# A change to a kernel

A Trainium2 kernel in raw Bass. Each change is traced through the code before it is run; then its result is given, and at the end why.

## The inputs

The reference program's inputs, by name, type and shape:

~~~text
x: float32 [128, 128, 256]
adj: float32 [128, 128, 128]
L0_gnn_W: float32 [256, 512]
L1_gnn_W_qk: float32 [128, 256]
L1_gnn_W_v: float32 [256, 256]
L2_gnn_W1: float32 [256, 256]
L2_gnn_b1: float32 [256]
L2_gnn_W2: float32 [256, 256]
L2_gnn_b2: float32 [256]
L2_gnn_W3: float32 [256, 256]
L2_gnn_b3: float32 [256]
L3_gnn_Wv: float32 [256, 256]
L3_gnn_bv: float32 [256]
L3_gnn_aw: float32 [512, 1]
L3_gnn_ab: float32 [1]
L3_gnn_Wk: float32 [3, 256, 256]
L3_gnn_bk: float32 [3, 256]
~~~

## The kernel

This version passes the check below. Parts that the changes do not touch are left out, as marked.

~~~python
from contextlib import ExitStack
import concourse.bass as bass
from concourse import mybir
F32 = mybir.dt.float32
F32R = mybir.dt.float32r
ALU = mybir.AluOpType
ACT = mybir.ActivationFunctionType
AX_X = mybir.AxisListType.X
P = 128
BANKS = 8
LAYERNORM_EPS = 1e-5
DEGREE_EPS = 1e-6
ROW_SUM_EPS = 1e-12
LEAKY_SLOPE = 0.2
# ... lines 15 to 30 stand in the diff
def build(nc, x, adj, adj_t, w0_t, wqk_t, wv_t, w1, w2, w3, b12, b3, att_w, att_b, att_vec, att_c, wk, bk, out):
    graphs, nodes, feat = x.shape
    att = wqk_t.shape[1] // 2
    hops = wk.shape[0]
# ... lines 35 to 37 left out
    fc = feat // P
    x_d = x.rearrange("(j g) n d -> j n g d", g=2)
    adj_d = adj.rearrange("(j g) n m -> j n g m", g=2)
    adj_t_d = adj_t.rearrange("(j g) m n -> j m g n", g=2)
    out_d = out.rearrange("(j g) n d -> j n g d", g=2)
    with ExitStack() as ctx:
        def sb(name, shape, dt=F32):
            return ctx.enter_context(nc.sbuf_tensor(name, shape, dt))
        def pair_buf(name, shape, dt=F32):
            return [sb(f"{name}_p{p}", shape, dt) for p in range(2)]
        def split_buf(name, shape):
            return [(sb(f"{name}_hi_p{p}", shape, F32R), sb(f"{name}_lo_p{p}", shape, F32R)) for p in range(2)]
# ... lines 50 to 65 stand in the diff
        att_b_row = sb("att_b_row", [P, feat])
        att_cols_w = sb("att_cols_w", [P, fc, 2])
        x0 = pair_buf("x0", [P, 2, feat])
        x1 = pair_buf("x1", [P, 2, feat])
# ... lines 70 to 76 stand in the diff
        var_eps = [pair_buf(f"var_eps{l}", [P, 2]) for l in range(4)]
        rstd = [pair_buf(f"rstd{l}", [P, 2]) for l in range(4)]
        z = [pair_buf(f"z{l}", [P, 2, feat]) for l in range(4)]
        hT_a = split_buf("hT_a", [P, 2, fc, P])
        hT_b = split_buf("hT_b", [P, 2, fc, P])
# ... lines 82 to 90 stand in the diff
        deg_inv = pair_buf("deg_inv", [P, 2])
# ... lines 92 to 99 stand in the diff
        exp_bias = pair_buf("exp_bias", [2, 1])
        prob = pair_buf("prob", [2, P])
        prob_sum = pair_buf("prob_sum", [2, 1])
# ... lines 103 to 108 stand in the diff
        att_col = pair_buf("att_col", [P, 2, 2])
        pair_score = pair_buf("pair_score", [P, 2, P])
        leaky = pair_buf("leaky", [P, 2, P])
        expo = pair_buf("expo", [P, 2, P])
        alpha = pair_buf("alpha", [P, 2, P])
        row_sum = pair_buf("row_sum", [P, 2])
        row_inv = pair_buf("row_inv", [P, 2])
# ... lines 116 to 122 stand in the diff
        def each(names):
# ... lines 124 to 135 stand in the diff
        small_landed = sem("small_landed")
        w_hi, w_lo = sem("w_hi"), sem("w_lo")
        const_made = sem("const_made")
        att_made = sem("att_made")
        bias_made = sem("bias_made")
        def active(phase, t):
            return not isinstance(t, int) or 0 <= t - PHASE_LAG[phase] < groups
        def run(eng, steps, order, between=None):
# ... lines 144 to 153 left out
                one(t)
            for t in range(groups, groups + warm - 1):
# ... lines 156 to 165 stand in the diff
        @block.sync
        def _(sp):
            def load(name, dst, src, reader, n, p):
                if before(n) is not None:
                    sp.wait_ge(reader, before(n))
                sp.dma_start(dst[p][:], src[n - 1]).then_inc(landed[name][p], 16)
# ... lines 172 to 180 stand in the diff
                sp.wait_ge(got["y"], n)
                sp.dma_start(out_d[n - 1], y[p][:]).then_inc(landed["out"][p], 16)
# ... lines 183 to 225 left out
        def _(pool):
            nc.gpsimd.memset(ident[:], 0.0).then_inc(const_made, 1)
            pool.wait_ge(const_made, 1)
            nc.gpsimd.affine_select(out=ident[:], in_=ident[:], compare_op=ALU.not_equal, fill=1.0, base=0,
# ... lines 230 to 310 stand in the diff
            size = 1
            for d in dims:
# ... lines 313 to 320 left out
        def _(act):
            def weights(phase):
# ... lines 323 to 344 stand in the diff
                    act.wait_ge(got["prob_n"], before(n))
                nc.scalar.activation(prob[p][:], view("logit_row", p, P)[0:2, :], ACT.Exp, bias=exp_bias[p][:, 0:1],
                                     scale=float(att) ** -0.5, accum_out=prob_sum[p][:, 0:1]).then_inc(got["prob"], 1)
            def hidden(step, layer):
# ... lines 349 to 362 stand in the diff
                v = view("att_rows", p, 2, P)
                if before(n) is not None:
                    act.wait_ge(got["leaky"], before(n))
# ... lines 366 to 376 left out
            run(act, {
                "adj_norm": take_hi("adj_norm", adjT_n, ACT.Copy, 2, P),
# ... lines 379 to 393 stand in the diff
            }, ORDER, lambda t: weights("BC"[t]) if t < 2 else None)
        @block.vector
        def _(dve):
            def weights(phase):
# ... lines 398 to 404 stand in the diff
                    for i in range(1, hops):
                        other = bias_hops[:, 0, :] if i == 1 else bias_diff[:]
                        if i > 1:
# ... lines 408 to 416 stand in the diff
                dve.wait_ge(small_landed, 16 * SMALL_LOADS)
                for c in range(fc):
# ... lines 419 to 428 left out
            def moments(l, src, n, p):
# ... lines 430 to 434 left out
                    dve.wait_ge(got[f"z{l}"], before(n))
                dve.nop(nofuse=True)
# ... lines 437 to 444 stand in the diff
                dve.wait_ge(landed["adj_a"][p], landed_count(n, p))
                nc.vector.reduce_sum(deg[p][:], adj_a[p][:], AX_X).then_inc(got["deg"], 1)
                dve.wait_ge(got["deg"], n)
# ... lines 448 to 456 stand in the diff
                    dve.wait_ge(hi[step], n)
                    nc.vector.tensor_tensor(l[:], view(step, p, *dims), h[:].bitcast(F32),
                                            ALU.subtract).then_inc(read[step], 1)
                return do
            def take_relu_lo(step, halves):
                def do(t, n, p):
                    h, l = halves[p]
                    dve.wait_ge(hi[step], n)
                    b = bank_of[step, p][:]
                    nc.vector.scalar_tensor_tensor(l[:].rearrange("p a b c -> p (a b c)"), b, 0.0,
                                                   h[:].bitcast(F32).rearrange("p a b c -> p (a b c)"), ALU.max,
                                                   ALU.subtract).then_inc(read[step], 1)
# ... lines 469 to 494 stand in the diff
                dve.wait_ge(mm["logit_row"], n)
                nc.vector.reduce_max(logit_max[p][:], view("logit_row", p, P)[0:2, :],
                                     AX_X).then_inc(got["logit_max"], 1)
                dve.wait_ge(got["logit_max"], n)
                if before(n) is not None:
# ... lines 500 to 506 stand in the diff
                if before(n) is not None:
                    dve.wait_ge(mm["prob_col"], before(n))
                nc.vector.tensor_scalar(prob_n[p][:], prob[p][:], prob_inv[p][:, 0:1], None,
# ... lines 510 to 548 stand in the diff
                    dve.wait_ge(got["expo"], before(n))
                s = pair_score[p][:]
                nc.vector.scalar_tensor_tensor(leaky[p][:], s, LEAKY_SLOPE, s, ALU.mult,
                                               ALU.max).then_inc(got["leaky"], 1)
# ... lines 553 to 589 stand in the diff
        def _(pe):
            def free_bank(t, step, p):
# ... lines 592 to 603 left out
            def product(out_ap, left, right, start=True, stop=True):
                (lh, ll), (rh, rl) = left, right
                nc.tensor.matmul(out_ap, lh, rl, start=start, stop=False, skip_group_check=True)
                nc.tensor.matmul(out_ap, ll, rh, start=False, stop=False, skip_group_check=True)
                return nc.tensor.matmul(out_ap, lh, rh, start=False, stop=stop, skip_group_check=True)
            def pick(halves, *index):
                return tuple(h[(slice(None), *index)] for h in halves)
            def turn(step, l):
                def do(t, n, p):
                    free_bank(t, step, p)
                    pe.wait_ge(got[f"z{l}"], n)
                    v = view(step, p, 2, fc, P)
                    for g in range(2):
                        for c in range(fc):
                            last = nc.tensor.transpose(v[:, g, c, :], z[l][p][:, g, c * P:(c + 1) * P], ident[:])
                    last.then_inc(mm[step], 1)
                return do
            def turn_rows(step, src, ready):
                def do(t, n, p):
                    free_bank(t, step, p)
                    pe.wait_ge(got[ready], n)
                    v = view(step, p, 2, P)
                    for g in range(2):
                        last = nc.tensor.transpose(v[:, g, :], src[p][:, g, :], ident[:])
                    last.then_inc(mm[step], 1)
                return do
            def project(step, actT, ready, w, cols):
                def do(t, n, p):
                    free_bank(t, step, p)
                    pe.wait_ge(ready, n)
                    v = view(step, p, 2, cols)
                    for g in range(2):
                        for c in range(fc):
                            last = product(v[:, g, :], pick(actT[p], g, c), pick(w, c), start=c == 0,
# ... lines 638 to 643 stand in the diff
                    pe.wait_ge(ready, n)
                    v = view(step, p, 2, feat)
# ... lines 646 to 665 left out
            def spread(step, nodesT, moved, cols, ready):
                def do(t, n, p):
                    free_bank(t, step, p)
                    for r in ready:
                        pe.wait_ge(r, n)
                    v = view(step, p, 2, cols)
                    for g in range(2):
                        last = product(v[:, g, :], pick(nodesT[p], g), pick(moved[p], g))
                    last.then_inc(mm[step], 1)
                return do
            def spread_hidden(step, ready):
# ... lines 677 to 690 stand in the diff
                nc.tensor.matmul(view("logit_row", p, P)[0:2, :], logit[p][:], ident[:], start=True,
                                 stop=True).then_inc(mm["logit_row"], 1)
            def prob_column(t, n, p):
                free_bank(t, "prob_col", p)
                pe.wait_ge(got["prob_n"], n)
                nc.tensor.matmul(view("prob_col", p, 2), prob_n[p][:], ident[0:2, 0:2], start=True,
# ... lines 697 to 703 stand in the diff
                last.then_inc(mm["att_rows"], 1)
            pe.wait_ge(const_made, 3)
            pe.wait_ge(w_lo, W_OF_PHASE["A"][1])
            run(pe, {
                "adj_norm": turn_rows("adj_norm", adj_n, "adj_n"),
                "turn0": turn("turn0", 0),
                "sage_y": project("sage_y", hT_a, read["turn0"], w_agg, feat),
# ... lines 711 to 735 stand in the diff
_OUT = (128, 128, 256)
def kernel(**inputs):
# ... lines 738 to 761 left out
~~~

## The check

Each version is built for the chip and then run in the instruction-level simulator with its race detector on. The run must end, and the outputs must be finite and agree with the reference within bounds. A version can fail by a data race, a semaphore race, a deadlock, NaN or inf, wrong values, a read of memory that it has not written, or a refusal by the build. The simulator fills memory that was never written with NaN and refuses most reads of bytes that still belong to an earlier tile. The race detector takes semaphore waits and drains, with what follows from them, as order. Queue order serves between TensorE's matmuls and transposes, except in the row-tile case below; on another engine it does not order a compute instruction's write after an earlier compute instruction's read, whatever the distance. It also counts as data races, when nothing orders them, two engines on one PSUM bank and 32-partition quadrant, reads included; two matmuls from different row tiles of one tiling mode into one bank and quadrant; and two Pool instructions in which different Q7 cores both read or both write the same 16 partitions, the cores being counted from each operand's start partition. A wait on an engine's compute instruction covers its earlier compute instructions. Most reads of SBUF or PSUM bytes last written under another tensor's name are refused, padding included.

## Change 1, to the kernel above

~~~diff
--- before.py
+++ after.py
@@ -15,16 +15,19 @@
 SMALL_LOADS = 7
 PHASE_LAG = {"A": 0, "B": 1, "C": 2}
 PLACES = [
-    ("A", "norm0", 0.0), ("A", "adj_norm", 1.0), ("A", "turn0", 4.0), ("A", "sage_y", 7.0), ("A", "sage", 10.0),
-    ("A", "norm1", 12.0), ("A", "turn1", 17.0), ("A", "qk", 20.0), ("A", "adj_k", 23.0), ("A", "logit_row", 26.0),
-    ("A", "softmax", 27.0), ("A", "value", 28.0), ("A", "prob_col", 31.0),
-    ("B", "norm2", 1.5), ("B", "turn2", 6.0), ("B", "sup1", 9.0), ("B", "hid1", 13.0), ("B", "sup2", 17.0),
-    ("B", "hid2", 21.0), ("B", "sup3", 25.0), ("B", "gcn", 29.0),
-    ("C", "norm3", -1.0), ("C", "turn3", 3.0), ("C", "att_cols", 5.0), ("C", "diff_y", 7.0), ("C", "att_rows", 8.5),
-    ("C", "leaky", 10.0), ("C", "alpha", 11.5), ("C", "trans", 15.0), ("C", "diff_z", 18.0), ("C", "diffuse", 23.0),
+    ("A", "norm0", 0.0), ("A", "scale0", 1.5), ("A", "adj_norm", 3.0), ("A", "turn0", 4.0), ("A", "sage_y", 7.0),
+    ("A", "sage", 10.0), ("A", "norm1", 12.0), ("A", "scale1", 14.0), ("A", "turn1", 15.5), ("A", "qkv0", 18.0),
+    ("A", "qkv1", 19.0), ("A", "adj_k", 22.0), ("A", "logit_row", 24.0), ("A", "softmax", 25.0), ("A", "quotient", 26.0),
+    ("A", "prob_col", 28.0),
+    ("B", "norm2", 1.5), ("B", "scale2", 3.0), ("B", "turn2", 6.0), ("B", "sup1", 9.0), ("B", "hid1", 12.0),
+    ("B", "sup2", 16.5), ("B", "hid2", 19.5), ("B", "sup3", 24.0), ("B", "gcn", 28.0),
+    ("C", "norm3", -1.0), ("C", "scale3", 0.5), ("C", "turn3", 2.0), ("C", "diff_y0", 5.0), ("C", "diff_y1", 6.0),
+    ("C", "att_rows", 8.5), ("C", "leaky", 10.0), ("C", "alpha", 11.5), ("C", "trans", 14.0), ("C", "diff_z", 17.0),
+    ("C", "diffuse", 22.0),
 ]
 PAIR_SHIFT = 3.0
-NO_PRODUCTS = ("norm0", "norm1", "norm2", "norm3", "softmax", "leaky", "alpha")
+NO_PRODUCTS = ("norm0", "norm1", "norm2", "norm3", "scale0", "scale1", "scale2", "scale3", "softmax", "quotient",
+               "leaky", "alpha")
 ORDER = [(phase, step, p) for _, phase, step, p in
          sorted((at + PAIR_SHIFT * p, phase, step, p) for phase, step, at in PLACES for p in range(2))]
 PE_ORDER = [x for x in ORDER if x[1] not in NO_PRODUCTS]
@@ -50,16 +53,16 @@
         def weight(name, cols):
             return sb(f"{name}_hi", [P, fc, cols], F32R), sb(f"{name}_lo", [P, fc, cols], F32R)
         w_self, w_agg = weight("w_self", feat), weight("w_agg", feat)
-        w_qk, w_val = weight("w_qk", 2 * att), weight("w_val", feat)
+        w_qkv = weight("w_qkv", 2 * att + feat)
         w_gcn = [weight(f"w_gcn{i}", feat) for i in range(3)]
-        w_hop = [weight(f"w_hop{i}", feat) for i in range(hops)]
-        w_att = weight("w_att", 2)
+        w_hop = [weight(f"w_hop{i}", feat + 2 * (i == hops - 1)) for i in range(hops)]
         ident = sb("ident", [P, P])
         minus_half = sb("minus_half", [P, 2])
         bias_hid = sb("bias_hid", [P, 2, fc])
         bias_gcn = sb("bias_gcn", [P, feat])
         bias_hops = sb("bias_hops", [P, hops, feat])
         bias_diff = sb("bias_diff", [P, feat])
+        minus_bias_diff = sb("minus_bias_diff", [P, feat])
         att_bias = sb("att_bias", [P, 4])
         att_stage = sb("att_stage", [P, fc, feat])
         att_rows_w = sb("att_rows_w", [P, 2, feat])
@@ -70,7 +73,8 @@
         x2 = pair_buf("x2", [P, 2, feat])
         x3 = pair_buf("x3", [P, 2, feat])
         x2_bias = pair_buf("x2_bias", [P, 2, feat])
-        x3_kept = pair_buf("x3_kept", [P, 2, feat])
+        x3_bias = pair_buf("x3_bias", [P, 2, feat])
+        floored = pair_buf("floored", [P, 2, feat])
         y = pair_buf("y", [P, 2, feat])
         stats = [pair_buf(f"stats{l}", [P, 2, 6]) for l in range(4)]
         mean_var = [pair_buf(f"mean_var{l}", [P, 2, 2]) for l in range(4)]
@@ -82,9 +86,8 @@
         hT_c = split_buf("hT_c", [P, 2, fc, P])
         adj_a = pair_buf("adj_a", [P, 2, P])
         adj_c = pair_buf("adj_c", [P, 2, P])
-        adjT_a_in = pair_buf("adjT_a_in", [P, 2, P])
+        adjT_a = pair_buf("adjT_a", [P, 2, P])
         adjT_b_in = pair_buf("adjT_b_in", [P, 2, P])
-        adjT_a = split_buf("adjT_a", [P, 2, P])
         adjT_b = split_buf("adjT_b", [P, 2, P])
         deg = pair_buf("deg", [P, 2])
         deg_floor = pair_buf("deg_floor", [P, 2])
@@ -92,8 +95,7 @@
         adj_n = pair_buf("adj_n", [P, 2, P])
         adjT_n = split_buf("adjT_n", [P, 2, P])
         sage_y = split_buf("sage_y", [P, 2, feat])
-        q = pair_buf("q", [P, 2, att])
-        key = split_buf("key", [P, 2, att])
+        qkv = pair_buf("qkv", [P, 2, 2 * att + feat])
         qk_prod = pair_buf("qk_prod", [P, 2, att])
         logit = pair_buf("logit", [P, 2])
         logit_max = pair_buf("logit_max", [2, 1])
@@ -103,6 +105,7 @@
         prob_inv = pair_buf("prob_inv", [2, 1])
         prob_n = pair_buf("prob_n", [2, P])
         prob_col = pair_buf("prob_col", [P, 2])
+        sup_whole = pair_buf("sup_whole", [P, 2, feat])
         sup = split_buf("sup", [P, 2, feat])
         hid = pair_buf("hid", [P, fc, 2, P])
         hidT = split_buf("hidT", [P, fc, 2, P])
@@ -116,7 +119,7 @@
         trans = pair_buf("trans", [P, 2, P])
         transT = split_buf("transT", [P, 2, P])
         diff = split_buf("diff", [P, 2, feat])
-        stage = [*x2_bias, *z[2], *y, *x3_kept, *z[3]]
+        stage = [*x2_bias, *z[2], *y, *x3_bias, *z[3]]
         bank = [ctx.enter_context(nc.psum_tensor(f"bank{i}", [P, 512], F32)) for i in range(BANKS)]
         def sem(name):
             return ctx.enter_context(nc.semaphore(name))
@@ -124,12 +127,12 @@
             return {name: sem(name) for name in names.split()}
         mm = {s: sem(f"{s}_mm") for _, s, _ in PLACES if s not in NO_PRODUCTS}
         hi = {s: sem(f"{s}_hi") for s in
-              "adj_norm turn0 sage_y turn1 qk turn2 sup1 hid1 sup2 hid2 sup3 turn3 diff_y trans diff_z".split()}
+              "adj_norm turn0 sage_y turn1 turn2 hid1 hid2 sup3 turn3 diff_y0 diff_y1 trans diff_z".split()}
         read = {s: sem(f"{s}_read") for s in mm}
         got = each("stats0 stats1 stats2 stats3 moments0 moments1 moments2 moments3 var_eps0 var_eps1 var_eps2 "
-                   "var_eps3 rstd0 rstd1 rstd2 rstd3 z0 z1 z2 z3 deg deg_floor deg_inv adj_n adjT_a_hi adjT_a "
-                   "adjT_b_hi adjT_b q logit_max exp_bias prob prob_inv prob_n prob_col x2 x2_bias x3_kept "
-                   "hid1_half hid2_half leaky expo alpha row_inv trans diff_sum y")
+                   "var_eps3 rstd0 rstd1 rstd2 rstd3 z0 z1 z2 z3 deg deg_floor deg_inv adj_n "
+                   "adjT_b_hi adjT_b logit_max exp_bias prob prob_inv prob_n x2_bias x3_bias att_cols prob_col "
+                   "hid1_split hid2_split leaky expo alpha row_inv trans y")
         landed = {name: [sem(f"{name}_landed_p{p}") for p in range(2)]
                   for name in "x0 adj_a adjT_a adjT_b adj_c out".split()}
         w_landed = [sem(f"w_landed{i}") for i in range(10)]
@@ -156,10 +159,16 @@
                 one(t)
         def before(n):
             return None if isinstance(n, int) and n <= 2 else n - 2
+        def landed_count(n, p):
+            return (n + (1 - p)) // 2 * 16 if isinstance(n, int) else (n + (1 - p)) * 8
         block = ctx.enter_context(nc.Block())
+        def part(halves, a, b):
+            return tuple(h[:, :, a:b] for h in halves)
+        w_att = part(w_hop[hops - 1], feat, feat + 2)
         w_sources = [
-            (w0_t[feat:2 * feat, :], w_agg), (w0_t[0:feat, :], w_self), (wqk_t, w_qk), (wv_t, w_val),
-            (w1, w_gcn[0]), (w2, w_gcn[1]), (w3, w_gcn[2]), (wk[2], w_hop[2]), (wk[1], w_hop[1]), (wk[0], w_hop[0]),
+            (w0_t[feat:2 * feat, :], w_agg), (w0_t[0:feat, :], w_self), (wqk_t, part(w_qkv, 0, 2 * att)),
+            (wv_t, part(w_qkv, 2 * att, 2 * att + feat)), (w1, w_gcn[0]), (w2, w_gcn[1]), (w3, w_gcn[2]),
+            (wk[2], part(w_hop[2], 0, feat)), (wk[1], w_hop[1]), (wk[0], w_hop[0]),
         ]
         W_OF_PHASE = {"A": (0, 4), "B": (4, 7), "C": (7, 10)}
         W_ATT = 11
@@ -172,9 +181,9 @@
             def first_loads(t, n, p):
                 load("adj_a", adj_a, adj_d, got["adj_n"], n, p)
                 load("x0", x0, x_d, read["sage"], n, p)
-                load("adjT_a", adjT_a_in, adj_t_d, got["adjT_a"], n, p)
+                load("adjT_a", adjT_a, adj_t_d, mm["adj_k"], n, p)
             def gcn_load(t, n, p):
-                load("adjT_b", adjT_b_in, adj_t_d, got["adjT_b"], n, p)
+                load("adjT_b", adjT_b_in, adj_t_d, mm["gcn"], n, p)
             def diffusion_load(t, n, p):
                 load("adj_c", adj_c, adj_d, got["alpha"], n, p)
             def store(t, n, p):
@@ -230,81 +239,42 @@
                                     pattern=[[-1, P]], channel_multiplier=1).then_inc(const_made, 1)
             nc.gpsimd.memset(minus_half[:], -0.5).then_inc(const_made, 1)
             pool.wait_ge(const_made, 3)
-            def normalize(l, src, transposed, n, p):
-                pool.wait_ge(got[f"moments{l}"], n)
-                pool.nop(nofuse=True)
-                nc.gpsimd.tensor_scalar(var_eps[l][p][:], mean_var[l][p][:, :, 1], LAYERNORM_EPS, None,
-                                        ALU.add).then_inc(got[f"var_eps{l}"], 1)
-                pool.wait_ge(got[f"var_eps{l}"], n)
-                nc.gpsimd.tensor_tensor(rstd[l][p][:], var_eps[l][p][:], minus_half[:],
-                                        ALU.pow).then_inc(got[f"rstd{l}"], 1)
-                pool.wait_ge(got[f"rstd{l}"], n)
-                if before(n) is not None:
-                    pool.wait_ge(mm[transposed], before(n))
-                pool.nop(nofuse=True)
-                for g in range(2):
-                    last = nc.gpsimd.tensor_scalar(z[l][p][:, g, :], src[p][:, g, :], mean_var[l][p][:, g, 0:1],
-                                                   rstd[l][p][:, g:g + 1], ALU.subtract, ALU.mult)
-                last.then_inc(got[f"z{l}"], 1)
-            def split_adj(name, src, halves, last_user, n, p):
-                pool.wait_ge(landed[name][p], ((n + (1 - p)) // 2) * 16 if isinstance(n, int) else (n + (1 - p)) * 8)
-                if before(n) is not None:
-                    pool.wait_ge(last_user, before(n))
-                h, l = halves[p]
-                pool.nop(nofuse=True)
-                nc.gpsimd.tensor_copy(h[:], src[p][:]).then_inc(got[f"{name}_hi"], 1)
-                pool.wait_ge(got[f"{name}_hi"], n)
-                nc.gpsimd.tensor_tensor(l[:], src[p][:], h[:].bitcast(F32), ALU.subtract).then_inc(got[name], 1)
-            def norm0(t, n, p):
-                normalize(0, x0, "turn0", n, p)
-                pool.wait_ge(got["deg_inv"], n)
-                if before(n) is not None:
-                    pool.wait_ge(mm["adj_norm"], before(n))
-                pool.nop(nofuse=True)
-                for g in range(2):
-                    last = nc.gpsimd.tensor_scalar(adj_n[p][:, g, :], adj_a[p][:, g, :], deg_inv[p][:, g:g + 1], None,
-                                                   ALU.mult)
-                last.then_inc(got["adj_n"], 1)
-            def norm1(t, n, p):
-                normalize(1, x1, "turn1", n, p)
-                split_adj("adjT_a", adjT_a_in, adjT_a, mm["adj_k"], n, p)
-            def norm2(t, n, p):
-                normalize(2, x2, "turn2", n, p)
+            def inverse_deviation(l):
+                def do(t, n, p):
+                    pool.wait_ge(got[f"moments{l}"], n)
+                    pool.nop(nofuse=True)
+                    nc.gpsimd.tensor_scalar(var_eps[l][p][:], mean_var[l][p][:, :, 1], LAYERNORM_EPS, None,
+                                            ALU.add).then_inc(got[f"var_eps{l}"], 1)
+                    pool.wait_ge(got[f"var_eps{l}"], n)
+                    nc.gpsimd.tensor_tensor(rstd[l][p][:], var_eps[l][p][:], minus_half[:],
+                                            ALU.pow).then_inc(got[f"rstd{l}"], 1)
+                return do
+            def gcn_side(t, n, p):
+                pool.wait_ge(read["prob_col"], n)
                 if before(n) is not None:
                     pool.wait_ge(read["gcn"], before(n))
                 if isinstance(n, int) and n == 1:
                     pool.wait_ge(small_landed, 16 * SMALL_LOADS)
                 nc.gpsimd.tensor_tensor(x2_bias[p][:], x2[p][:], bias_gcn[:].unsqueeze(1).to_broadcast([P, 2, feat]),
                                         ALU.add).then_inc(got["x2_bias"], 1)
-            def turn2(t, n, p):
-                split_adj("adjT_b", adjT_b_in, adjT_b, mm["gcn"], n, p)
-            def norm3(t, n, p):
-                normalize(3, x3, "turn3", n, p)
-                if before(n) is not None:
-                    pool.wait_ge(got["y"], before(n))
-                pool.nop(nofuse=True)
-                nc.gpsimd.tensor_copy(x3_kept[p][:], x3[p][:]).then_inc(got["x3_kept"], 1)
-            def split_hidden(step):
-                def do(t, n, p):
-                    pool.wait_ge(read[step], n)
-                    h, l = hidT[p]
-                    pool.nop(nofuse=True)
-                    nc.gpsimd.tensor_copy(h[:], hid[p][:]).then_inc(hi[step], 1)
-                    pool.wait_ge(hi[step], n)
-                    nc.gpsimd.tensor_tensor(l[:], hid[p][:], h[:].bitcast(F32),
-                                            ALU.subtract).then_inc(got[f"{step}_half"], 1)
-                return do
-            def alpha_rows(t, n, p):
-                pool.wait_ge(got["row_inv"], n)
-                if before(n) is not None:
-                    pool.wait_ge(mm["trans"], before(n))
-                pool.nop(nofuse=True)
-                for g in range(2):
-                    last = nc.gpsimd.tensor_scalar(trans[p][:, g, :], alpha[p][:, g, :], row_inv[p][:, g:g + 1], None,
-                                                   ALU.mult)
-                last.then_inc(got["trans"], 1)
-            run(pool, {"norm0": norm0, "norm1": norm1, "norm2": norm2, "turn2": turn2, "norm3": norm3,
-                       "hid1": split_hidden("hid1"), "hid2": split_hidden("hid2"), "alpha": alpha_rows}, ORDER)
+                pool.wait_ge(got["adjT_b_hi"], n)
+                h, l = adjT_b[p]
+                nc.gpsimd.tensor_tensor(l[:], adjT_b_in[p][:], h[:].bitcast(F32), ALU.subtract).then_inc(got["adjT_b"], 1)
+            def diffusion_side(t, n, p):
+                pool.wait_ge(read["gcn"], n)
+                if isinstance(n, int) and n == 1:
+                    pool.wait_ge(bias_made, hops)
+                nc.gpsimd.tensor_tensor(x3_bias[p][:], x3[p][:], bias_diff[:].unsqueeze(1).to_broadcast([P, 2, feat]),
+                                        ALU.add).then_inc(got["x3_bias"], 1)
+            def finish(t, n, p):
+                pool.wait_ge(got["x3_bias"], n)
+                if before(n) is not None:
+                    pool.wait_ge(landed["out"][p], landed_count(n, p) - 16)
+                pool.wait_ge(read["diffuse"], n)
+                nc.gpsimd.tensor_tensor(y[p][:], floored[p][:], x3_bias[p][:], ALU.add).then_inc(got["y"], 1)
+            run(pool, {"norm0": inverse_deviation(0), "norm1": inverse_deviation(1), "norm2": inverse_deviation(2),
+                       "norm3": inverse_deviation(3), "turn2": gcn_side, "turn3": diffusion_side,
+                       "diffuse": finish}, ORDER)
         bank_of = {(step, p): bank[i % BANKS] for i, (_, step, p) in enumerate(PE_ORDER)}
         assert len(PE_ORDER) % BANKS == 0
         def view(step, p, *dims):
@@ -323,22 +293,35 @@
                 for i in range(*W_OF_PHASE[phase]):
                     half = w_sources[i][1][0]
                     act.wait_ge(w_landed[i], 16)
-                    nc.scalar.activation(half[:], stage[i][:, :, 0:half.shape[2]], ACT.Copy).then_inc(w_hi, 1)
+                    nc.scalar.activation(half[:, :, :], stage[i][:, :, 0:half.shape[2]], ACT.Copy).then_inc(w_hi, 1)
                 if phase == "C":
                     act.wait_ge(att_made, 4)
-                    nc.scalar.activation(w_att[0][:], att_cols_w[:], ACT.Copy).then_inc(w_hi, 1)
+                    nc.scalar.activation(w_att[0], att_cols_w[:], ACT.Copy).then_inc(w_hi, 1)
             def take_hi(step, halves, func, *dims):
                 def do(t, n, p):
                     act.wait_ge(mm[step], n)
                     nc.scalar.activation(halves[p][0][:], view(step, p, *dims), func).then_inc(hi[step], 1)
                 return do
-            def qk(t, n, p):
-                act.wait_ge(mm["qk"], n)
-                v = view("qk", p, 2, 2 * att)
-                nc.scalar.activation(key[p][0][:], v[:, :, att:2 * att], ACT.Copy).then_inc(hi["qk"], 1)
-                if before(n) is not None:
-                    act.wait_ge(read["adj_k"], before(n))
-                nc.scalar.activation(q[p][:], v[:, :, 0:att], ACT.Copy).then_inc(got["q"], 1)
+            def take_whole(step):
+                def do(t, n, p):
+                    act.wait_ge(mm[step], n)
+                    nc.scalar.activation(sup_whole[p][:], view(step, p, 2, feat), ACT.Copy).then_inc(read[step], 1)
+                return do
+            def take_qkv(step, g):
+                def do(t, n, p):
+                    act.wait_ge(mm[step], n)
+                    if before(n) is not None:
+                        act.wait_ge(read["prob_col"], before(n))
+                    nc.scalar.activation(qkv[p][:, g, :], view(step, p, 2 * att + feat), ACT.Copy).then_inc(read[step], 1)
+                return do
+            def take_hi_graph(step, g):
+                def do(t, n, p):
+                    act.wait_ge(mm[step], n)
+                    nc.scalar.activation(diff[p][0][:, g, :], view(step, p, feat), ACT.Copy).then_inc(hi[step], 1)
+                return do
+            def adj_hi(t, n, p):
+                act.wait_ge(landed["adjT_b"][p], landed_count(n, p))
+                nc.scalar.activation(adjT_b[p][0][:], adjT_b_in[p][:], ACT.Copy).then_inc(got["adjT_b_hi"], 1)
             def softmax(t, n, p):
                 act.wait_ge(got["exp_bias"], n)
                 if before(n) is not None:
@@ -349,14 +332,16 @@
                 def do(t, n, p):
                     act.wait_ge(mm[step], n)
                     if step == "hid2":
-                        act.wait_ge(got["hid1_half"], n)
+                        act.wait_ge(got["hid1_split"], n)
                     elif before(n) is not None:
-                        act.wait_ge(got["hid2_half"], before(n))
+                        act.wait_ge(got["hid2_split"], before(n))
                     v = view(step, p, fc, 2, P)
                     for c in range(fc):
                         last = nc.scalar.activation(hid[p][:, c], v[:, c], ACT.Relu,
                                                     bias=bias_hid[:, layer, c:c + 1])
                     last.then_inc(read[step], 1)
+                    act.wait_ge(read[step], n)
+                    nc.scalar.activation(hidT[p][0][:], hid[p][:], ACT.Copy).then_inc(hi[step], 1)
                 return do
             def att_rows(t, n, p):
                 act.wait_ge(mm["att_rows"], n)
@@ -379,15 +364,15 @@
                 "turn0": take_hi("turn0", hT_a, ACT.Relu, 2, fc, P),
                 "sage_y": take_hi("sage_y", sage_y, ACT.Copy, 2, feat),
                 "turn1": take_hi("turn1", hT_a, ACT.Relu, 2, fc, P),
-                "qk": qk, "softmax": softmax,
-                "turn2": take_hi("turn2", hT_b, ACT.Relu, 2, fc, P),
-                "sup1": take_hi("sup1", sup, ACT.Copy, 2, feat),
+                "qkv0": take_qkv("qkv0", 0), "qkv1": take_qkv("qkv1", 1), "softmax": softmax,
+                "norm2": adj_hi, "turn2": take_hi("turn2", hT_b, ACT.Relu, 2, fc, P),
+                "sup1": take_whole("sup1"),
                 "hid1": hidden("hid1", 0),
-                "sup2": take_hi("sup2", sup, ACT.Copy, 2, feat),
+                "sup2": take_whole("sup2"),
                 "hid2": hidden("hid2", 1),
                 "sup3": take_hi("sup3", sup, ACT.Copy, 2, feat),
                 "turn3": take_hi("turn3", hT_c, ACT.Relu, 2, fc, P),
-                "diff_y": take_hi("diff_y", diff, ACT.Copy, 2, feat),
+                "diff_y0": take_hi_graph("diff_y0", 0), "diff_y1": take_hi_graph("diff_y1", 1),
                 "att_rows": att_rows, "leaky": exponent,
                 "trans": take_hi("trans", transT, ACT.Copy, 2, P),
                 "diff_z": take_hi("diff_z", diff, ACT.Copy, 2, feat),
@@ -398,7 +383,7 @@
                 for i in range(*W_OF_PHASE[phase]):
                     h, l = w_sources[i][1]
                     dve.wait_ge(w_hi, i + 1)
-                    nc.vector.tensor_tensor(l[:], stage[i][:, :, 0:h.shape[2]], h[:].bitcast(F32),
+                    nc.vector.tensor_tensor(l[:, :, :], stage[i][:, :, 0:h.shape[2]], h[:, :, :].bitcast(F32),
                                             ALU.subtract).then_inc(w_lo, 1)
                 if phase == "B":
                     attention_weights()
@@ -408,9 +393,12 @@
                             dve.wait_ge(bias_made, i - 1)
                         nc.vector.tensor_tensor(bias_diff[:], other, bias_hops[:, i, :],
                                                 ALU.add).then_inc(bias_made, 1)
+                    dve.wait_ge(bias_made, hops - 1)
+                    nc.vector.tensor_scalar(minus_bias_diff[:], bias_diff[:], -1.0, None,
+                                            ALU.mult).then_inc(bias_made, 1)
                 if phase == "C":
                     dve.wait_ge(w_hi, W_ATT)
-                    nc.vector.tensor_tensor(w_att[1][:], att_cols_w[:], w_att[0][:].bitcast(F32),
+                    nc.vector.tensor_tensor(w_att[1], att_cols_w[:], w_att[0].bitcast(F32),
                                             ALU.subtract).then_inc(w_lo, 1)
             def attention_weights():
                 junk = leaky[0][:].rearrange("p g m -> p (g m)")
@@ -437,8 +425,16 @@
                 for g in range(2):
                     last = nc.vector.bn_aggr(mean_var[l][p][:, g, :], stats[l][p][:, g, :])
                 last.then_inc(got[f"moments{l}"], 1)
-            def landed_count(n, p):
-                return (n + (1 - p)) // 2 * 16 if isinstance(n, int) else (n + (1 - p)) * 8
+            def scale(l, src):
+                def do(t, n, p):
+                    dve.wait_ge(got[f"rstd{l}"], n)
+                    if before(n) is not None:
+                        dve.wait_ge(mm[f"turn{l}"], before(n))
+                    for g in range(2):
+                        last = nc.vector.tensor_scalar(z[l][p][:, g, :], src[p][:, g, :], mean_var[l][p][:, g, 0:1],
+                                                       rstd[l][p][:, g:g + 1], ALU.subtract, ALU.mult)
+                    last.then_inc(got[f"z{l}"], 1)
+                return do
             def norm0(t, n, p):
                 dve.wait_ge(landed["x0"][p], landed_count(n, p))
                 moments(0, x0, n, p)
@@ -448,9 +444,14 @@
                 nc.vector.tensor_scalar(deg_floor[p][:], deg[p][:], DEGREE_EPS, None,
                                         ALU.max).then_inc(got["deg_floor"], 1)
                 dve.wait_ge(got["deg_floor"], n)
-                if before(n) is not None:
-                    dve.wait_ge(got["adj_n"], before(n))
                 nc.vector.reciprocal(deg_inv[p][:], deg_floor[p][:]).then_inc(got["deg_inv"], 1)
+                dve.wait_ge(got["deg_inv"], n)
+                if before(n) is not None:
+                    dve.wait_ge(mm["adj_norm"], before(n))
+                for g in range(2):
+                    last = nc.vector.tensor_scalar(adj_n[p][:, g, :], adj_a[p][:, g, :], deg_inv[p][:, g:g + 1], None,
+                                                   ALU.mult)
+                last.then_inc(got["adj_n"], 1)
             def take_lo(step, halves, *dims):
                 def do(t, n, p):
                     h, l = halves[p]
@@ -469,26 +470,18 @@
                 return do
             def sage(t, n, p):
                 dve.wait_ge(mm["sage"], n)
-                if before(n) is not None:
-                    dve.wait_ge(read["value"], before(n))
-                    dve.wait_ge(got["z1"], before(n))
                 nc.vector.scalar_tensor_tensor(x1[p][:], view("sage", p, 2, feat), 0.0, x0[p][:], ALU.max,
                                                ALU.add).then_inc(read["sage"], 1)
             def norm1(t, n, p):
                 dve.wait_ge(read["sage"], n)
                 moments(1, x1, n, p)
-            def qk(t, n, p):
-                dve.wait_ge(hi["qk"], n)
-                dve.wait_ge(got["q"], n)
-                nc.vector.tensor_tensor(key[p][1][:], view("qk", p, 2, 2 * att)[:, :, att:2 * att],
-                                        key[p][0][:].bitcast(F32), ALU.subtract).then_inc(read["qk"], 1)
             def adj_k(t, n, p):
                 dve.wait_ge(mm["adj_k"], n)
                 if before(n) is not None:
                     dve.wait_ge(mm["logit_row"], before(n))
                 v = view("adj_k", p, 2, att)
                 for g in range(2):
-                    last = nc.vector.tensor_tensor_reduce(qk_prod[p][:, g, :], v[:, g, :], q[p][:, g, :], 1.0, 0.0,
+                    last = nc.vector.tensor_tensor_reduce(qk_prod[p][:, g, :], v[:, g, :], qkv[p][:, g, 0:att], 1.0, 0.0,
                                                           ALU.mult, ALU.add, logit[p][:, g:g + 1])
                 last.then_inc(read["adj_k"], 1)
             def logit_row(t, n, p):
@@ -500,7 +493,7 @@
                     dve.wait_ge(got["prob"], before(n))
                 nc.vector.tensor_scalar(exp_bias[p][:], logit_max[p][:], -float(att) ** -0.5, None,
                                         ALU.mult).then_inc(got["exp_bias"], 1)
-            def value(t, n, p):
+            def quotient(t, n, p):
                 dve.wait_ge(got["prob"], n)
                 nc.vector.reciprocal(prob_inv[p][:], prob_sum[p][:]).then_inc(got["prob_inv"], 1)
                 dve.wait_ge(got["prob_inv"], n)
@@ -510,39 +503,49 @@
                                         ALU.mult).then_inc(got["prob_n"], 1)
             def prob_column(t, n, p):
                 dve.wait_ge(mm["prob_col"], n)
-                nc.vector.tensor_copy(prob_col[p][:], view("prob_col", p, 2)).then_inc(read["prob_col"], 1)
+                nc.vector.tensor_copy(prob_col[p][:], view("prob_col", p, 2)).then_inc(got["prob_col"], 1)
+                dve.wait_ge(got["prob_col"], n)
+                if before(n) is not None:
+                    dve.wait_ge(got["x2_bias"], before(n))
+                for g in range(2):
+                    last = nc.vector.scalar_tensor_tensor(x2[p][:, g, :], qkv[p][:, g, 2 * att:], prob_col[p][:, g:g + 1],
+                                                          x1[p][:, g, :], ALU.mult, ALU.add)
+                last.then_inc(read["prob_col"], 1)
+            def norm2(t, n, p):
                 dve.wait_ge(read["prob_col"], n)
-                dve.wait_ge(mm["value"], n)
-                if before(n) is not None:
-                    dve.wait_ge(got["z2"], before(n))
-                    dve.wait_ge(got["x2_bias"], before(n))
-                v = view("value", p, 2, feat)
-                nc.vector.scalar_tensor_tensor(x2[p][:, 0, :], v[:, 0, :], prob_col[p][:, 0:1], x1[p][:, 0, :],
-                                               ALU.mult, ALU.add)
-                nc.vector.scalar_tensor_tensor(x2[p][:, 1, :], v[:, 1, :], prob_col[p][:, 1:2], x1[p][:, 1, :],
-                                               ALU.mult, ALU.add).then_inc(read["value"], 1)
-            def norm2(t, n, p):
-                dve.wait_ge(read["value"], n)
                 moments(2, x2, n, p)
+            def split_hidden(step):
+                def do(t, n, p):
+                    dve.wait_ge(hi[step], n)
+                    h, l = hidT[p]
+                    nc.vector.tensor_tensor(l[:], hid[p][:], h[:].bitcast(F32),
+                                            ALU.subtract).then_inc(got[f"{step}_split"], 1)
+                return do
             def gcn(t, n, p):
                 dve.wait_ge(mm["gcn"], n)
                 dve.wait_ge(got["x2_bias"], n)
                 if before(n) is not None:
-                    dve.wait_ge(got["z3"], before(n))
-                    dve.wait_ge(got["x3_kept"], before(n))
+                    dve.wait_ge(got["x3_bias"], before(n))
                 nc.vector.tensor_tensor(x3[p][:], view("gcn", p, 2, feat), x2_bias[p][:],
                                         ALU.add).then_inc(read["gcn"], 1)
             def norm3(t, n, p):
                 dve.wait_ge(read["gcn"], n)
                 moments(3, x3, n, p)
-            def att_cols(t, n, p):
-                dve.wait_ge(mm["att_cols"], n)
-                v = view("att_cols", p, 2, 2)
-                if before(n) is not None:
-                    dve.wait_ge(read["att_rows"], before(n))
-                nc.vector.tensor_copy(att_col[p][:, :, 0], v[:, :, 0])
-                nc.vector.tensor_scalar(att_col[p][:, :, 1], v[:, :, 1], att_bias[:, 3:4], None,
-                                        ALU.add).then_inc(read["att_cols"], 1)
+            def diff_y(step, g):
+                def do(t, n, p):
+                    dve.wait_ge(hi[step], n)
+                    v = view(step, p, feat + 2)
+                    if before(n) is not None:
+                        dve.wait_ge(read["att_rows"], before(n))
+                    nc.vector.tensor_copy(att_col[p][:, g, 0:1], v[:, feat:feat + 1])
+                    last = nc.vector.tensor_scalar(att_col[p][:, g, 1:2], v[:, feat + 1:feat + 2], att_bias[:, 3:4],
+                                                   None, ALU.add)
+                    if g == 1:
+                        last.then_inc(got["att_cols"], 1)
+                    h, l = diff[p]
+                    nc.vector.tensor_tensor(l[:, g, :], v[:, 0:feat], h[:, g, :].bitcast(F32),
+                                            ALU.subtract).then_inc(read[step], 1)
+                return do
             def leaky_relu(t, n, p):
                 dve.wait_ge(read["att_rows"], n)
                 if before(n) is not None:
@@ -553,37 +556,40 @@
             def alpha_rows(t, n, p):
                 dve.wait_ge(landed["adj_c"][p], landed_count(n, p))
                 dve.wait_ge(got["expo"], n)
-                if before(n) is not None:
-                    dve.wait_ge(got["trans"], before(n))
                 for g in range(2):
                     last = nc.vector.tensor_tensor_reduce(alpha[p][:, g, :], adj_c[p][:, g, :], expo[p][:, g, :], 1.0,
                                                           ROW_SUM_EPS, ALU.mult, ALU.add, row_sum[p][:, g:g + 1])
                 last.then_inc(got["alpha"], 1)
                 dve.wait_ge(got["alpha"], n)
                 nc.vector.reciprocal(row_inv[p][:], row_sum[p][:]).then_inc(got["row_inv"], 1)
+                dve.wait_ge(got["row_inv"], n)
+                if before(n) is not None:
+                    dve.wait_ge(mm["trans"], before(n))
+                for g in range(2):
+                    last = nc.vector.tensor_scalar(trans[p][:, g, :], alpha[p][:, g, :], row_inv[p][:, g:g + 1], None,
+                                                   ALU.mult)
+                last.then_inc(got["trans"], 1)
             def diffuse(t, n, p):
                 dve.wait_ge(mm["diffuse"], n)
                 if before(n) is not None:
-                    dve.wait_ge(landed["out"][p], landed_count(n, p) - 16)
-                nc.vector.tensor_tensor(y[p][:], view("diffuse", p, 2, feat),
-                                        bias_diff[:].unsqueeze(1).to_broadcast([P, 2, feat]),
-                                        ALU.add).then_inc(read["diffuse"], 1)
-                dve.wait_ge(read["diffuse"], n)
-                dve.wait_ge(got["x3_kept"], n)
-                nc.vector.scalar_tensor_tensor(y[p][:], y[p][:], 0.0, x3_kept[p][:], ALU.max,
-                                               ALU.add).then_inc(got["y"], 1)
+                    dve.wait_ge(got["y"], before(n))
+                nc.vector.tensor_tensor(floored[p][:], view("diffuse", p, 2, feat),
+                                        minus_bias_diff[:].unsqueeze(1).to_broadcast([P, 2, feat]),
+                                        ALU.max).then_inc(read["diffuse"], 1)
             weights("A")
             run(dve, {
                 "norm0": norm0, "norm1": norm1, "norm2": norm2, "norm3": norm3,
+                "scale0": scale(0, x0), "scale1": scale(1, x1), "scale2": scale(2, x2), "scale3": scale(3, x3),
                 "adj_norm": take_lo("adj_norm", adjT_n, 2, P),
                 "turn0": take_relu_lo("turn0", hT_a), "turn1": take_relu_lo("turn1", hT_a),
                 "turn2": take_relu_lo("turn2", hT_b), "turn3": take_relu_lo("turn3", hT_c),
-                "sage_y": take_lo("sage_y", sage_y, 2, feat), "sage": sage, "qk": qk, "adj_k": adj_k,
-                "logit_row": logit_row, "value": value, "prob_col": prob_column,
-                "sup1": take_lo("sup1", sup, 2, feat), "sup2": take_lo("sup2", sup, 2, feat),
+                "sage_y": take_lo("sage_y", sage_y, 2, feat), "sage": sage, "adj_k": adj_k,
+                "logit_row": logit_row, "quotient": quotient, "prob_col": prob_column,
+                "hid1": split_hidden("hid1"), "hid2": split_hidden("hid2"),
                 "sup3": take_lo("sup3", sup, 2, feat), "gcn": gcn,
-                "att_cols": att_cols, "leaky": leaky_relu, "alpha": alpha_rows, "trans": take_lo("trans", transT, 2, P),
-                "diff_y": take_lo("diff_y", diff, 2, feat), "diff_z": take_lo("diff_z", diff, 2, feat),
+                "diff_y0": diff_y("diff_y0", 0), "diff_y1": diff_y("diff_y1", 1),
+                "leaky": leaky_relu, "alpha": alpha_rows, "trans": take_lo("trans", transT, 2, P),
+                "diff_z": take_lo("diff_z", diff, 2, feat),
                 "diffuse": diffuse,
             }, ORDER, lambda t: weights("BC"[t]) if t < 2 else None)
         @block.tensor
@@ -638,6 +644,15 @@
                                            stop=c == fc - 1)
                     last.then_inc(mm[step], 1)
                 return do
+            def project_graph(step, g, actT, ready, w, cols):
+                def do(t, n, p):
+                    free_bank(t, step, p)
+                    pe.wait_ge(ready, n)
+                    for c in range(fc):
+                        last = product(view(step, p, cols), pick(actT[p], g, c), pick(w, c), start=c == 0,
+                                       stop=c == fc - 1)
+                    last.then_inc(mm[step], 1)
+                return do
             def project_hidden(step, ready, w):
                 def do(t, n, p):
                     free_bank(t, step, p)
@@ -677,14 +692,24 @@
                 def do(t, n, p):
                     free_bank(t, step, p)
                     pe.wait_ge(ready, n)
-                    pe.wait_ge(got["adjT_b"], n)
+                    if step == "hid1":
+                        pe.wait_ge(landed["adjT_b"][p], landed_count(n, p))
                     v = view(step, p, fc, 2, P)
                     for g in range(2):
                         for c in range(fc):
-                            last = product(v[:, c, g, :], pick(sup[p], g, slice(c * P, (c + 1) * P)),
-                                           pick(adjT_b[p], g))
+                            last = nc.tensor.matmul(v[:, c, g, :], sup_whole[p][:, g, c * P:(c + 1) * P],
+                                                    adjT_b_in[p][:, g, :], start=True, stop=True)
                     last.then_inc(mm[step], 1)
                 return do
+            def adj_k(t, n, p):
+                free_bank(t, "adj_k", p)
+                pe.wait_ge(read["qkv1"], n)
+                pe.wait_ge(landed["adjT_a"][p], landed_count(n, p))
+                v = view("adj_k", p, 2, att)
+                for g in range(2):
+                    last = nc.tensor.matmul(v[:, g, :], adjT_a[p][:, g, :], qkv[p][:, g, att:2 * att], start=True,
+                                            stop=True)
+                last.then_inc(mm["adj_k"], 1)
             def logit_row(t, n, p):
                 free_bank(t, "logit_row", p)
                 pe.wait_ge(read["adj_k"], n)
@@ -697,7 +722,7 @@
                                  stop=True).then_inc(mm["prob_col"], 1)
             def att_rows(t, n, p):
                 free_bank(t, "att_rows", p)
-                pe.wait_ge(read["att_cols"], n)
+                pe.wait_ge(got["att_cols"], n)
                 v = view("att_rows", p, 2, P)
                 for g in range(2):
                     last = nc.tensor.transpose(v[:, g, :], att_col[p][:, g, 0:1].to_broadcast([P, P]), ident[:])
@@ -711,25 +736,25 @@
                 "sage": project_and_spread("sage", hT_a, read["turn0"], w_self, adjT_n, sage_y,
                                            [read["adj_norm"], read["sage_y"]]),
                 "turn1": turn("turn1", 1),
-                "qk": project("qk", hT_a, read["turn1"], w_qk, 2 * att),
-                "adj_k": spread("adj_k", adjT_a, key, att, [read["qk"], got["adjT_a"]]),
+                "qkv0": project_graph("qkv0", 0, hT_a, read["turn1"], w_qkv, 2 * att + feat),
+                "qkv1": project_graph("qkv1", 1, hT_a, read["turn1"], w_qkv, 2 * att + feat),
+                "adj_k": adj_k,
                 "logit_row": logit_row,
-                "value": project("value", hT_a, read["turn1"], w_val, feat),
                 "prob_col": prob_column,
                 "turn2": turn("turn2", 2),
                 "sup1": project("sup1", hT_b, read["turn2"], w_gcn[0], feat),
                 "hid1": spread_hidden("hid1", read["sup1"]),
-                "sup2": project_hidden("sup2", got["hid1_half"], w_gcn[1]),
+                "sup2": project_hidden("sup2", got["hid1_split"], w_gcn[1]),
                 "hid2": spread_hidden("hid2", read["sup2"]),
-                "sup3": project_hidden("sup3", got["hid2_half"], w_gcn[2]),
-                "gcn": spread("gcn", adjT_b, sup, feat, [read["sup3"]]),
+                "sup3": project_hidden("sup3", got["hid2_split"], w_gcn[2]),
+                "gcn": spread("gcn", adjT_b, sup, feat, [got["adjT_b"], read["sup3"]]),
                 "turn3": turn("turn3", 3),
-                "att_cols": project("att_cols", hT_c, read["turn3"], w_att, 2),
-                "diff_y": project("diff_y", hT_c, read["turn3"], w_hop[2], feat),
+                "diff_y0": project_graph("diff_y0", 0, hT_c, read["turn3"], w_hop[2], feat + 2),
+                "diff_y1": project_graph("diff_y1", 1, hT_c, read["turn3"], w_hop[2], feat + 2),
                 "att_rows": att_rows,
                 "trans": turn_rows("trans", trans, "trans"),
                 "diff_z": project_and_spread("diff_z", hT_c, read["turn3"], w_hop[1], transT, diff,
-                                             [read["trans"], read["diff_y"]]),
+                                             [read["trans"], read["diff_y0"], read["diff_y1"]]),
                 "diffuse": project_and_spread("diffuse", hT_c, read["turn3"], w_hop[0], transT, diff,
                                               [read["diff_z"]]),
             }, ORDER, lambda t: pe.wait_ge(w_lo, (W_OF_PHASE["B"][1], W_ATT)[t]) if t < 2 else None)
~~~

### Trace

1. Hunks in order.
- PLACES/NO_PRODUCTS: new scale0..3, quotient, qkv0/1, diff_y0/1; qk, value and att_cols go.
- Buffers: w_qkv, w_hop[2] of feat+2, minus_bias_diff, x3_bias, floored, single adjT_a, qkv, sup_whole.
- Semaphores: hi, got; landed_count moves outward; part, w_att, w_sources.
- SP: load waits on mm adj_k and mm gcn.
- Pool: keeps rstd, x2_bias and the adjT_b low half; gains x3_bias and the y sum.
- ACT: qkv, sup_whole, adjT_b high half, hidT high half.
- DVE: scale, adj_n, trans, hidden low half, x2, diff_y, floored.
- PE: project_graph, fp32 adj_k and hid1/hid2, new wait lists.

2. Banks. Product steps per pair are A 10 (adj_norm, turn0, sage_y, sage, turn1, qkv0, qkv1, adj_k, logit_row, prob_col), B 7, C 7: 24, times two is 48, and 48 % 8 = 0. The old "qk" view held 2 * 2*att columns in 512, so att is at most 128 with feat 256; 2*att+feat is then at most 512. diff_y needs 258. Each fits one bank.

3. Cycles over ORDER. Chain A: norm0 0, scale0 1.5, turn0 4, sage 10, norm1 12, scale1 14, turn1 15.5, qkv1 19, adj_k 22, logit_row 24, softmax 25, quotient 26, prob_col 28; norm2 is at 1.5 one trip later. B and C rise likewise. Back waits, such as prob_col on x2_bias n-2 (position 6 of the same trip), gcn on x3_bias n-2 (position 2) and diffuse on y n-2, point earlier. SP's run table is left out; its new waits concern pair n-2.

4. Stage aliases. stage[7] is x3_bias p1, read in weights("C") between t=1 and t=2. Pool's diffusion_side for n=2 waits read["gcn"] 2, which precedes those reads on DVE. Is it a race? Pool has already passed got["moments3"] >= 2 (norm3 p1 at 2.0, turn3 p1 at 5.0), issued by DVE after weights("C"), and DVE waited w_hi there. Ordered. stage[6] is read between t=0 and t=1, before gcn 1. z[3] is covered by rstd3, then moments3.

5. LayerNorm. scale waits got rstd, which follows moments, so mean_var and rstd are ready; mm turn n-2 frees z. The next moments waits got z n-2, which covers the DVE reads of mean_var. Pool rewrites rstd after moments n, a later DVE instruction than scale n-2. x0 reloads on read["sage"], behind scale0.

6. sage lost its waits on value and z1. x1 of n-2 is read by DVE norm1, scale1 and prob_column. For n=3: mm["sage"] 3 follows PE's wait for read["turn0"] 3, a DVE instruction after prob_column 1. That covers the reads. x3's lost z3 wait closes through read["sup3"] n (24, after scale3 at 0.5); x3_bias n-2 covers Pool.

7. x3_bias on Pool: finish n-2 reads it, diffusion_side n writes it, and queue order would not serve. In between, norm3 does `pool.wait_ge(got[f"var_eps{l}"], n)` on a Pool instruction younger than finish n-2, so the earlier read is covered. floored is rewritten after got["y"] n-2; y after landed["out"]: n=3, p=0 gives 32-16=16, the first store.

8. adj_n, same-engine. reciprocal rewrites deg_inv with its old wait removed; the wait on got["deg"] n is on a younger DVE instruction than adj_n n-2. `dve.wait_ge(got["deg_inv"], n)` covers the read after write that the Trainium skill's VectorE page calls unsafe without a semaphore. trans has the row_inv wait and mm trans n-2.

9. qkv. ACT writes after read["prob_col"] n-2, and DVE had waited mm adj_k there, so PE's read is done too. PE waits read["qkv1"], covering graph 0 as well. adjT_a: PE waits its landing, and the reload waits mm adj_k n-2. Both matmul operands are F32. g=1's start clears only has_written bits, and g=0 accumulates no further.

10. adjT_b. ACT copies the high half after landing; Pool subtracts after got adjT_b_hi; PE gcn waits got adjT_b. The reload waits mm gcn n-2, covering ACT, Pool, hid1 and hid2. The rewrite of the halves follows that landing. hid2 has no landing wait but follows hid1 on PE.

11. sup_whole: the sup2 write waits mm sup2 n, after hid1 n on PE; sup1 n follows hid2 n-2. hid: read[step] is waited before the copy, and hid2 waits hid1_split. hidT high is rewritten after mm hid2 n, behind sup2 n.

12. diff_y. DVE waits hi[step], so ACT and DVE do not meet in the bank. Columns 256 and 257 come from w_att inside w_hop[2], written before w_lo reaches 11, which PE waits for. att_cols is raised at g=1, and covers g=0. diff_z waits both reads.

13. Bias arithmetic: max(v, -b) + (x3 + b) = max(v + b, 0) + x3, the old result. bias_made gets hops-1 increments plus one, which Pool awaits. minus_bias_diff reaches diffuse through later DVE reads and mm.

14. Space, att=128, feat 256, in KiB: weights 40; constants 11.5; eight x-like pairs 32; z 16; hT 24; adj_a, adj_c, adjT_a, adjT_b_in 8; adjT_b, adj_n, adjT_n 10; sage_y 8; qkv 8; qk_prod 2; prob and prob_n 2; sup_whole 4; sup 8; hid and hidT 12; pair_score to alpha 8; trans and transT 6; diff 8. The sum is 207.5, 212480 bytes. Small tensors add about 1 to 2.2 KB, giving about 214000 against 212992 (208 KiB, the SBUF page of the Trainium skill says "≈208"). With att=64 it is 5 KiB less, 207360 plus about 2200 = 209600, which fits. The printed input list gives att: `L1_gnn_W_qk` is [128, 256] and `att = wqk_t.shape[1] // 2`, so att is 64. Joining a narrow q/k product to v, as the two attention columns are joined to diff_y, fits an att below 128.

15. Weighing. No wait, alias or shape seen fails. The riskiest new access is Pool's rewrite of x3_bias over its own earlier read, closed by the var_eps3 wait. An SBUF refusal would threaten at att 128. A pass is forecast.

Verdict before the run: it passes the check (chance of passing: 77 in 100).

### Result

The version passed the check.

## Why change 1 passed

A near version failed with a data race:

~~~text
PsumBankConflict: PSUM bank conflict (core 0): DVE READ(bank3) and the earlier Activation READ(bank3) both use PSUM bank 3, partitions 0-31, and nothing orders them: the earlier instruction is Activation instruction #67 and engine DVE is only synchronized with Activation instructions through #65.
Prior Instruction I-658 : ACT Activation wait:S[diff_y0_mm]>=1 out=[dt.float32r@diff_hi_p0_set:[[512, 128], [1, 256]]] in=[dt.float32@bank3_set:[[512, 128], [1, 256]], 0, 1, 0] func=ActivationFunctionType.Copy  update:S[diff_y0_hi]++1
[cut]
~~~

From that version to this one:

~~~diff
--- before.py
+++ after.py
@@ -534,5 +534,5 @@
             def diff_y(step, g):
                 def do(t, n, p):
-                    dve.wait_ge(mm[step], n)
+                    dve.wait_ge(hi[step], n)
                     v = view(step, p, feat + 2)
                     if before(n) is not None:
@@ -543,5 +543,4 @@
                     if g == 1:
                         last.then_inc(got["att_cols"], 1)
-                    dve.wait_ge(hi[step], n)
                     h, l = diff[p]
                     nc.vector.tensor_tensor(l[:, g, :], v[:, 0:feat], h[:, g, :].bitcast(F32),
~~~

The easiest place to break is `diff_y`. One bank now holds the hop product and, in `v[:, feat:feat + 1]` and `v[:, feat + 1:feat + 2]`, the two attention columns. ACT's `take_hi_graph` reads `view(step, p, feat)` of that bank after `mm[step]` and then raises `hi[step]`. DVE reads the attention columns from the same bank. This version opens with `dve.wait_ge(hi[step], n)`, so all three DVE reads follow ACT's read.

The near version opened with `dve.wait_ge(mm[step], n)` and waited on `hi[step]` only before the subtract. ACT and DVE were then released by the same matmul. The message reports bank3: Activation instruction #67, I-658, waits `S[diff_y0_mm]>=1`, while DVE is synchronized only through #65. The DVE instruction is not named; it is likely the `tensor_copy` into `att_col`, the first bank read after the early wait.

Disjoint columns and two reads give no protection. That rule is in the check and in the Trainium skill's PSUM page, which measured ScalarE read against VectorE read in one bank and quadrant as a `PSUM_COLLISION`, mostly with wrong data. The near version could therefore collide on a chip whenever the two reads overlap in time (not run). Later, `read[step]` is raised by the subtract, behind both column reads, and `att_rows` waits for `got["att_cols"]`, raised at `g == 1`.

The trace in hindsight. The forecast was right. Step 12 decided it: "DVE waits hi[step], so ACT and DVE do not meet in the bank" is what does not hold in the near version, where that wait stands only before the subtract. Step 15 ranked the rewrite of `x3_bias` as riskier; that risk is real and closed as step 7 says, through the `var_eps3` wait. The bank count of 48 and the sum of 212480 bytes recount correctly. Step 3 leaned on SP's unprinted run table, and step 4 on the unprinted body of `run` for when `weights("C")` is issued. The pass settles that the build found space and that no order was missing in the simulator.

To carry over. When a change joins a second product into a PSUM bank that another engine already reads, check that every read by the new reader, disjoint columns included, is ordered with the other engine's read, one waiting for the other, and not just behind the matmul.
